# Ordering of the edge-feature products against the sort's PSUM use at the start of a four-layer GNN kernel

A Trainium2 kernel in raw Bass, reviewed for correctness before it was run.

## The reference

~~~python
import numpy as np
import jax
import jax.numpy as jnp
def _softmax(x, axis=-1):
    return jax.nn.softmax(x, axis=axis)
def _gelu(x):
    return jax.nn.gelu(x, approximate=True)
def _silu(x):
    return jax.nn.silu(x)
def _sigmoid(x):
    return jax.nn.sigmoid(x)
def _layernorm(x, axis=-1, eps=1e-05):
    m = jnp.mean(x, axis=axis, keepdims=True)
    v = jnp.var(x, axis=axis, keepdims=True)
    return (x - m) / jnp.sqrt(v + eps)
def _scatter_add(tgt, idx, src, axis=0):
    return tgt.at[idx].add(src)
def _segment_sum(src, seg, n):
    return jax.ops.segment_sum(src, seg, n)
kernel_name = 'mk_gnn_preln_d4_gnn_r16_819a9d'
def setup_inputs(seed: int=0):
    np.random.seed(seed)
    _w = jnp.asarray
    def _rec_inputs():
        import jax
        import jax.numpy as jnp
        _gk = jax.random.key(seed)
        x = -0.0001006 + 1 * jax.random.normal(jax.random.fold_in(_gk, 1), (6250, 96), jnp.float32)
        src = jax.random.randint(jax.random.fold_in(_gk, 2), (100000,), 0, 6250, jnp.int32)
        dst = jnp.minimum((6250 * jax.random.uniform(jax.random.fold_in(_gk, 3), (100000,)) ** 2.0).astype(jnp.int32), 99999)
        _o = jnp.argsort(dst, stable=True)
        src = src[_o]
        dst = dst[_o]
        edge_attr_32 = 0.000196303 + 1.00016 * jax.random.normal(jax.random.fold_in(_gk, 12), (100000, 32), jnp.float32)
        edge_type_8 = jax.random.randint(jax.random.fold_in(_gk, 14), (100000,), 0, 8, jnp.int32)
        return (x, src, dst, edge_attr_32, edge_type_8)
    x, src, dst, edge_attr_32, edge_type_8 = _rec_inputs()
    def _L0_gnn_setup():
        import jax, jax.numpy as jnp
        import numpy as np
        N_NODES = 3125
        N_EDGES = 50000
        IN_DIM = 96
        OUT_DIM = 96
        EDGE_DIM = 32
        BN_EPS = 1e-05
        key = jax.random.key(seed)
        ks = jax.random.split(key, 12)
        x = jax.random.normal(ks[0], (N_NODES, IN_DIM), dtype=jnp.float32)
        edge_index = jax.random.randint(ks[1], (2, N_EDGES), 0, N_NODES, dtype=jnp.int64)
        edge_attr = jax.random.normal(ks[2], (N_EDGES, EDGE_DIM), dtype=jnp.float32)
        We = jax.random.normal(ks[3], (EDGE_DIM, IN_DIM), dtype=jnp.float32) / np.sqrt(EDGE_DIM)
        be = jnp.zeros((IN_DIM,), dtype=jnp.float32)
        W1 = jax.random.normal(ks[4], (IN_DIM, OUT_DIM), dtype=jnp.float32) / np.sqrt(IN_DIM)
        b1 = jnp.zeros((OUT_DIM,), dtype=jnp.float32)
        W2 = jax.random.normal(ks[5], (OUT_DIM, OUT_DIM), dtype=jnp.float32) / np.sqrt(OUT_DIM)
        b2 = jnp.zeros((OUT_DIM,), dtype=jnp.float32)
        gamma = jnp.ones((OUT_DIM,), dtype=jnp.float32)
        beta = jnp.zeros((OUT_DIM,), dtype=jnp.float32)
        return {'x': x, 'edge_index': edge_index, 'edge_attr': edge_attr, 'We': We, 'be': be, 'W1': W1, 'b1': b1, 'W2': W2, 'b2': b2, 'gamma': gamma, 'beta': beta}
    _L0_gnn_all = _L0_gnn_setup()
    _L0_gnn_in = {k: v for k, v in _L0_gnn_all.items() if k in ('We', 'be', 'W1', 'b1', 'W2', 'b2', 'gamma', 'beta')}
    del _L0_gnn_all
    def _L1_gnn_setup():
        import jax, jax.numpy as jnp
        import numpy as np
        N_NODES = 3125
        def gcn_conv(x, src, dst, W, b, n):
            ones = jnp.ones(src.shape[0], dtype=x.dtype)
            deg = jax.ops.segment_sum(ones, dst, num_segments=n) + jnp.asarray(1.0, x.dtype)
            dinv = jax.lax.rsqrt(deg)
            h = x @ W
            norm = dinv[src] * dinv[dst]
            msg = h[src] * norm[:, None]
            out = jax.ops.segment_sum(msg, dst, num_segments=n)
            out = out + h * (dinv * dinv)[:, None] + b
            return out
        key = jax.random.key(seed)
        ks = jax.random.split(key, 9)
        C, D_T = (96, 384)
        E = 50000
        x = jax.random.normal(ks[0], (N_NODES, C), dtype=jnp.float32)
        edge_index = jax.random.randint(ks[1], (2, E), 0, N_NODES, dtype=jnp.int64)
        t_emb = jax.random.normal(ks[2], (1, D_T), dtype=jnp.float32)
        s = 1.0 / np.sqrt(C)
        W1 = jax.random.uniform(ks[3], (C, C), jnp.float32, -s, s)
        b1 = jnp.zeros((C,), jnp.float32)
        W2 = jax.random.uniform(ks[4], (C, C), jnp.float32, -s, s)
        b2 = jnp.zeros((C,), jnp.float32)
        st = 1.0 / np.sqrt(D_T)
        We = jax.random.uniform(ks[5], (D_T, C), jnp.float32, -st, st)
        be = jax.random.uniform(ks[6], (C,), jnp.float32, -st, st)
        return {'x': x, 'edge_index': edge_index, 't_emb': t_emb, 'W1': W1, 'b1': b1, 'W2': W2, 'b2': b2, 'We': We, 'be': be}
    _L1_gnn_all = _L1_gnn_setup()
    _L1_gnn_in = {k: v for k, v in _L1_gnn_all.items() if k in ('t_emb', 'W1', 'b1', 'W2', 'b2', 'We', 'be')}
    del _L1_gnn_all
    def _L2_gnn_setup():
        import jax, jax.numpy as jnp
        import numpy as np
        N_NODES = 3125
        N_EDGES = 50000
        H_DIM = 96
        N_RELS = 8
        N_BASES = 8
        SUBMAT = H_DIM // N_BASES
        N_LAYERS = 2
        key = jax.random.key(seed)
        k1, k2, k3, k4, k5, k6 = jax.random.split(key, 6)
        h = jax.random.normal(k1, (N_NODES, H_DIM), dtype=jnp.float32)
        weights = jax.random.normal(k2, (N_LAYERS, N_RELS, N_BASES, SUBMAT, SUBMAT), dtype=jnp.float32) * 0.1
        loop_w = jax.random.normal(k3, (N_LAYERS, H_DIM, H_DIM), dtype=jnp.float32) * 0.1
        bias = jnp.zeros((N_LAYERS, H_DIM), dtype=jnp.float32)
        src = jax.random.randint(k4, (N_EDGES,), 0, N_NODES, dtype=jnp.int64)
        dst = jax.random.randint(k5, (N_EDGES,), 0, N_NODES, dtype=jnp.int64)
        etype = jax.random.randint(k6, (N_EDGES,), 0, N_RELS, dtype=jnp.int64)
        return {'h': h, 'weights': weights, 'loop_w': loop_w, 'bias': bias, 'src': src, 'dst': dst, 'etype': etype}
    _L2_gnn_all = _L2_gnn_setup()
    _L2_gnn_in = {k: v for k, v in _L2_gnn_all.items() if k in ('weights', 'loop_w', 'bias')}
    del _L2_gnn_all
    def _L3_gnn_setup():
        import jax, jax.numpy as jnp
        import numpy as np
        K = 10
        ALPHA = 0.1
        BETA = 0.9
        N_NODES = 3125
        N_EDGES = 50000
        D_FEAT = 96
        key = jax.random.key(seed)
        k1, k2, k3 = jax.random.split(key, 3)
        x = jax.random.normal(k1, (N_NODES, D_FEAT), dtype=jnp.float32)
        row = jax.random.randint(k2, (N_EDGES,), 0, N_NODES, dtype=jnp.int64)
        col = jax.random.randint(k3, (N_EDGES,), 0, N_NODES, dtype=jnp.int64)
        edge_index = jnp.stack([row, col], axis=0)
        return {'x': x, 'edge_index': edge_index}
    _L3_gnn_all = _L3_gnn_setup()
    _L3_gnn_in = {k: v for k, v in _L3_gnn_all.items() if k in ()}
    del _L3_gnn_all
    return {'x': x, 'src': src, 'dst': dst, 'edge_attr_32': edge_attr_32, 'edge_type_8': edge_type_8, 'L0_gnn_We': _L0_gnn_in['We'], 'L0_gnn_be': _L0_gnn_in['be'], 'L0_gnn_W1': _L0_gnn_in['W1'], 'L0_gnn_b1': _L0_gnn_in['b1'], 'L0_gnn_W2': _L0_gnn_in['W2'], 'L0_gnn_b2': _L0_gnn_in['b2'], 'L0_gnn_gamma': _L0_gnn_in['gamma'], 'L0_gnn_beta': _L0_gnn_in['beta'], 'L1_gnn_t_emb': _L1_gnn_in['t_emb'], 'L1_gnn_W1': _L1_gnn_in['W1'], 'L1_gnn_b1': _L1_gnn_in['b1'], 'L1_gnn_W2': _L1_gnn_in['W2'], 'L1_gnn_b2': _L1_gnn_in['b2'], 'L1_gnn_We': _L1_gnn_in['We'], 'L1_gnn_be': _L1_gnn_in['be'], 'L2_gnn_weights': _L2_gnn_in['weights'], 'L2_gnn_loop_w': _L2_gnn_in['loop_w'], 'L2_gnn_bias': _L2_gnn_in['bias']}
def reference(x, src, dst, edge_attr_32, edge_type_8, L0_gnn_We, L0_gnn_be, L0_gnn_W1, L0_gnn_b1, L0_gnn_W2, L0_gnn_b2, L0_gnn_gamma, L0_gnn_beta, L1_gnn_t_emb, L1_gnn_W1, L1_gnn_b1, L1_gnn_W2, L1_gnn_b2, L1_gnn_We, L1_gnn_be, L2_gnn_weights, L2_gnn_loop_w, L2_gnn_bias):
    import jax
    import jax.numpy as jnp
    def _L0_gnn_ref(x, edge_index, edge_attr, We, be, W1, b1, W2, b2, gamma, beta):
        import jax, jax.numpy as jnp
        import numpy as np
        N_NODES = 3125
        N_EDGES = 50000
        IN_DIM = 96
        OUT_DIM = 96
        EDGE_DIM = 32
        BN_EPS = 1e-05
        src = edge_index[0]
        dst = edge_index[1]
        msg = jax.nn.relu(x[src] + edge_attr @ We + be)
        aggr = jax.ops.segment_sum(msg, dst, num_segments=x.shape[0])
        h = x + aggr
        h = jax.nn.relu(h @ W1 + b1) @ W2 + b2
        mean = jnp.mean(h, axis=0)
        var = jnp.mean(jnp.square(h - mean), axis=0)
        h = (h - mean) * jax.lax.rsqrt(var + BN_EPS) * gamma + beta
        return jax.nn.relu(h)
    def _L1_gnn_ref(x, edge_index, t_emb, W1, b1, W2, b2, We, be):
        import jax, jax.numpy as jnp
        import numpy as np
        N_NODES = 3125
        def gcn_conv(x, src, dst, W, b, n):
            ones = jnp.ones(src.shape[0], dtype=x.dtype)
            deg = jax.ops.segment_sum(ones, dst, num_segments=n) + jnp.asarray(1.0, x.dtype)
            dinv = jax.lax.rsqrt(deg)
            h = x @ W
            norm = dinv[src] * dinv[dst]
            msg = h[src] * norm[:, None]
            out = jax.ops.segment_sum(msg, dst, num_segments=n)
            out = out + h * (dinv * dinv)[:, None] + b
            return out
        src, dst = (edge_index[0], edge_index[1])
        n = x.shape[0]
        h = gcn_conv(x, src, dst, W1, b1, n)
        h = h + jax.nn.silu(t_emb @ We + be)
        h = jax.nn.silu(gcn_conv(h, src, dst, W2, b2, n))
        return x + h
    def _L2_gnn_ref(h, weights, loop_w, bias, src, dst, etype):
        import jax, jax.numpy as jnp
        import numpy as np
        N_NODES = 3125
        N_EDGES = 50000
        H_DIM = 96
        N_RELS = 8
        N_BASES = 8
        SUBMAT = H_DIM // N_BASES
        N_LAYERS = 2
        N, D = h.shape
        L, R, B, S, _ = weights.shape
        E = src.shape[0]
        in_deg = jax.ops.segment_sum(jnp.ones((E,), dtype=h.dtype), dst, num_segments=N)
        node_norm = jnp.where(in_deg > 0, 1.0 / jnp.maximum(in_deg, 1.0), 0.0)
        edge_norm = node_norm[dst][:, None]
        for l in range(L):
            xb = h.reshape(N, B, S)
            transformed = jnp.einsum('nbi,rbio->rnbo', xb, weights[l]).reshape(R, N, D)
            msg = transformed[etype, src] * edge_norm
            agg = jax.ops.segment_sum(msg, dst, num_segments=N)
            h_new = agg + h @ loop_w[l] + bias[l]
            h = jax.nn.relu(h_new) if l < L - 1 else h_new
        return h
    def _L3_gnn_ref(x, edge_index):
        import jax, jax.numpy as jnp
        import numpy as np
        K = 10
        ALPHA = 0.1
        BETA = 0.9
        N_NODES = 3125
        N_EDGES = 50000
        D_FEAT = 96
        n = x.shape[0]
        row, col = (edge_index[0], edge_index[1])
        ones = jnp.ones((edge_index.shape[1],), dtype=x.dtype)
        deg_row = jnp.maximum(jax.ops.segment_sum(ones, row, num_segments=n), 1.0)
        deg_col = jnp.maximum(jax.ops.segment_sum(ones, col, num_segments=n), 1.0)
        w = jax.lax.rsqrt(deg_row[row] * deg_col[col])
        def spmm(feat):
            msg = feat[col] * w[:, None]
            return jax.ops.segment_sum(msg, row, num_segments=n)
        h = x
        out = h
        for _ in range(K):
            out = spmm(out) * BETA + h * ALPHA
        theta = BETA ** K + ALPHA * sum((BETA ** i for i in range(K)))
        return out / jnp.asarray(theta, dtype=x.dtype)
    edge_index = jnp.stack([src, dst])
    h = jnp.maximum(_layernorm(x, axis=-1), 0.0)
    x = x + _L0_gnn_ref(h, edge_index, edge_attr_32, L0_gnn_We, L0_gnn_be, L0_gnn_W1, L0_gnn_b1, L0_gnn_W2, L0_gnn_b2, L0_gnn_gamma, L0_gnn_beta)
    h = jnp.maximum(_layernorm(x, axis=-1), 0.0)
    x = x + _L1_gnn_ref(h, edge_index, L1_gnn_t_emb, L1_gnn_W1, L1_gnn_b1, L1_gnn_W2, L1_gnn_b2, L1_gnn_We, L1_gnn_be)
    h = jnp.maximum(_layernorm(x, axis=-1), 0.0)
    x = x + _L2_gnn_ref(h, L2_gnn_weights, L2_gnn_loop_w, L2_gnn_bias, src, dst, edge_type_8)
    h = jnp.maximum(_layernorm(x, axis=-1), 0.0)
    x = x + _L3_gnn_ref(h, edge_index)
    return x
_drawn_inputs = setup_inputs
def setup_inputs(seed=0):
    import zlib
    import numpy as np
    out = dict(_drawn_inputs(seed))
    spreads = {'L0_gnn_be': (0.0, 0.1),
     'L0_gnn_b1': (0.0, 2.0),
     'L0_gnn_b2': (0.0, 2.0),
     'L0_gnn_gamma': (1.0, 0.2),
     'L0_gnn_beta': (0.0, 0.1),
     'L1_gnn_b1': (0.0, 0.365),
     'L1_gnn_b2': (0.0, 0.1),
     'L2_gnn_bias': (0.0, 0.1)}
    factors = {'L1_gnn_be': 8.0}
    for name, (base, spread) in spreads.items():
        noise = np.random.default_rng([zlib.crc32(name.encode()), seed]).standard_normal(out[name].shape)
        drawn = base * np.exp(spread * noise) if base else spread * noise
        out[name] = jnp.asarray(drawn.astype(out[name].dtype))
    for name, factor in factors.items():
        out[name] = (out[name] * factor).astype(out[name].dtype)
    return out
~~~

## The kernel before

This version failed with a data race:

~~~text
PsumBankConflict: PSUM bank conflict (core 0): PE WRITE(bank3) and the earlier Activation READ(bank3) both use PSUM bank 3, partitions 0-31, and nothing orders them: the earlier instruction is Activation instruction #21 and engine PE is only synchronized with Activation instructions through #18. Two engines may not access one 2048-byte PSUM bank within the same 32-partition quadrant at the same time, reads included and whether or not their bytes overlap (here partitions 0-127 on Activation and 0-127 on PE): the bank is one single-ported RAM per partition and the hardware does not arbitrate. On trn2 the NEFF runs to completion and NRT reports TRAINIUM_NC_ERROR_TYPE_PSUM_COLLISION (NRT_EXEC_COMPLETED_WITH_ERR, code 1004), a colliding read can return corrupted data and a colliding Activation or DVE write is mostly dropped; measured for every pairing of a PE write, an Activation read or write and a DVE read or write in one block, clean across quadrants and across banks. Order the two with a semaphore wait, or put them on different banks. (neuron-cc's scheduler fences such pairs, in a pass concourse does not run; Tile serializes the accesses to each PSUM bank.)
Prior Instruction I-2680 : ACT TensorCopy out=[dt.float32@staged_records_set+4104:[[4736, 128], [100, 3], [1, 96]]] in=[dt.float32@bank3_set:[[512, 128], [1, 288]]]  update:S[ea_used]++1
[cut]
~~~

Parts that the change does not touch are left out, as marked.

~~~python
import concourse.bass as bass
from concourse import mybir
from contextlib import ExitStack
F32, I32 = mybir.dt.float32, mybir.dt.int32
F16, F8, U8 = mybir.dt.float16, mybir.dt.float8e4, mybir.dt.uint8
ALU, ACT = mybir.AluOpType, mybir.ActivationFunctionType
X = mybir.AxisListType.X
P = 128
N, D, E = 6250, 96, 100000
NB = -(-N // P)
LAST = N - (NB - 1) * P
W = NB * D
ED = 32
RELS, BASES = 8, 8
SUB = D // BASES
T_DIM = 384
STEPS = 10
ALPHA, BETA = 0.1, 0.9
THETA = BETA ** STEPS + ALPHA * sum(BETA ** i for i in range(STEPS))
EC = E // P
ER = E - EC * P
ECP = EC + 1
CH = 71
NCH = EC // CH
assert NCH * CH == EC and NCH % 2 == 1
MC = 11
MCH = EC // MC
RING_S = 4
assert MCH * MC == EC and MCH % RING_S == RING_S - 1
GT = 8
SLOTS = 4
T = 832
assert T >= E // P + NB and T % (GT * SLOTS) == 0
ROUNDS = T // (GT * SLOTS)
PADT = GT
GROUPS = T // GT
RW = 4 + D
RS = D + 1
SW = 2
BANK = 512
CB = BANK // D
NQ = -(-NB // CB)
NT = -(-NB // 4)
CONSTS = 8
ZEROS = 20
WEIGHTS = 4 + 2 * (BASES + 2) + 4 + 4 + 4 + 2
SB = 7
SG = NB // SB
assert SG * SB == NB and SG == 7
GC = SB * P
PG = 2
HALF = GC // 2
PC = PG * GC
RING = 4
MOST = 16
ZS = 64.0
# ... lines 57 to 69 left out
def build(nc, x, src, dst, edge_attr_32, edge_type_8, L0_gnn_We, L0_gnn_be, L0_gnn_W1, L0_gnn_b1,
# ... lines 71 to 73 left out
    with ctx:
        ctx.enter_context(nc.allow_non_contiguous_dma("small weights, transposed on the way"))
        def sb(name, shape, dt=F32):
            return ctx.enter_context(nc.sbuf_tensor(name, shape, dt))
        def sem(name):
            return ctx.enter_context(nc.semaphore(name))
        rec_dst = nc.dram_tensor("rec_dst", (P * T, RW), I32).ap()
        rec_src = nc.dram_tensor("rec_src", (P * T, SW), I32).ap()
        table = nc.dram_tensor("node_table", (P * NB, D), F32).ap()
        table_rel = nc.dram_tensor("relation_table", (P * NB * RELS, D), F32).ap()
        table_rows = table.rearrange("(p b) f -> p (b f)", p=P)
        table_rel_rows = table_rel.rearrange("(p b r) f -> p b (r f)", p=P, b=NB)
        counts = nc.dram_tensor("edge_counts", (SG, P, NB * GC), U8).ap()
# ... lines 87 to 104 left out
        def work(k, dt=F32):
# ... lines 106 to 108 left out
            return v.bitcast(dt) if dt != F32 else v
        assert 6 * ECP <= W and RING_S * MC * ED + 2 * ECP <= NB * P
        ints = {"src": work(0, I32), "dst": work(1, I32), "type": work(2, I32)}
        blk = {"src": work(3), "dst": work(4)}
# ... lines 113 to 121 left out
        STAGE = 4736
# ... lines 123 to 141 left out
        col_no = bytes_of(stage_f, rel_bytes, PC, F16)
        assert rel_bytes + PC * 2 <= STAGE * 4 and RING_S * MC * RW <= STAGE
        over = sb("over_16", [P, NB * 4])
        slot_bytes = SB * GC
# ... lines 146 to 204 left out
        banks = [ctx.enter_context(nc.psum_tensor(f"bank{i}", [P, BANK], F32)) for i in range(8)]
# ... lines 206 to 228 left out
        ea_out = sem("ea_out")
        ea_used = sem("ea_used")
        staged = sem("staged")
        scattered = [sem(f"scattered{i}") for i in range(RING_S)]
# ... lines 233 to 306 left out
        def blocks(a, q=None, n=CB):
            v = a[:, :].rearrange("p (b f) -> p b f", f=D)
            return v if q is None else v[:, q * n:min(NB, (q + 1) * n), :]
        def by_node(s, lo=0, hi=NB):
            return s[:, lo:hi].unsqueeze(2).broadcast_to([P, hi - lo, D])
# ... lines 312 to 319 left out
        FIRST = {"L0": 0, "L1a": ROUNDS, "L1b": 2 * ROUNDS, "L2a": 3 * ROUNDS, "L2b": 4 * ROUNDS}
# ... lines 321 to 323 left out
        def _(sp):
# ... lines 325 to 331 left out
            def load_ea(slot, at, read):
                if read is not None:
                    sp.wait_ge(ea_read, read)
                sp.dma_start(ea_in[:, slot, :], ea_cols[:, bass.ds(at, MC * ED)]).then_inc(ea_arrived[slot], 16)
# ... lines 336 to 513 left out
        def _(act):
# ... lines 515 to 518 left out
            def keep_edges(slot, n, scattered_before=None):
                act.wait_ge(ea_read, n + 1)
                nc.scalar.copy(eaT[:, 0:2 * P], edge_T[:, 0:2 * P])
                nc.scalar.copy(eaT[0:3 * ED, 2 * P:3 * P], edge_T[0:3 * ED, 2 * P:3 * P]).then_inc(ea_kept, 1)
                if scattered_before is not None:
                    act.wait_ge(scattered[slot], scattered_before)
                act.wait_ge(ea_out, n + 1)
                for k in range(3):
                    m = min(4, MC - 4 * k)
                    last = nc.scalar.copy(stage[:, slot, 4 * k:4 * k + m, 4:RW].bitcast(F32),
                                          edge_out[k][:, 0:m * D].rearrange("p (c f) -> p c f", f=D))
                last.then_inc(ea_used, 1)
            def put_together(slot, at_col):
                nc.scalar.copy(stage[:, slot, :, 0:1], srow[:, bass.ds(at_col, MC)].unsqueeze(2))
                nc.scalar.copy(stage[:, slot, :, 1:2], rrow[:, bass.ds(at_col, MC)].unsqueeze(2))
                nc.scalar.copy(stage[:, slot, :, 2:3].bitcast(F32), dloc[:, bass.ds(at_col, MC)].unsqueeze(2))
                nc.scalar.copy(stage[:, slot, :, 3:4].bitcast(F32), sloc[:, bass.ds(at_col, MC)].unsqueeze(2))
                nc.scalar.copy(stage_pos[:, slot, :], record_row[:, bass.ds(at_col, MC)]).then_inc(staged, 1)
            act.wait_ge(memset_done, 1)
            for n in range(RING_S):
                keep_edges(n, n)
            act.wait_ge(pos_ready, 1)
            for n in range(RING_S):
                put_together(n, n * MC)
            with act.Fori(0, MCH // RING_S - 1) as i:
                for slot in range(RING_S):
                    n = RING_S * (i + 1) + slot
                    keep_edges(slot, n, (i + 1) * (16 * MC))
                    put_together(slot, n * MC)
            for slot in range(MCH % RING_S):
                n = MCH - MCH % RING_S + slot
                keep_edges(slot, n, MCH // RING_S * (16 * MC))
                put_together(slot, n * MC)
            act.wait_ge(ea_read, MCH + 1)
            nc.scalar.copy(eaT[0:ED, 0:ER], edge_T[0:ED, 0:ER]).then_inc(ea_kept, 1)
            act.wait_ge(scattered[RING_S - 1], 16 * MC * (MCH // RING_S))
            act.wait_ge(ea_out, MCH + 1)
            nc.scalar.copy(stage[0:ER, RING_S - 1, 0, 4:RW].bitcast(F32), edge_out[0][0:ER, 0:D])
            nc.scalar.copy(stage[0:ER, RING_S - 1, 0, 0:1], srow[0:ER, EC:ECP])
            nc.scalar.copy(stage[0:ER, RING_S - 1, 0, 1:2], rrow[0:ER, EC:ECP])
            nc.scalar.copy(stage[0:ER, RING_S - 1, 0, 2:3].bitcast(F32), dloc[0:ER, EC:ECP])
            nc.scalar.copy(stage[0:ER, RING_S - 1, 0, 3:4].bitcast(F32), sloc[0:ER, EC:ECP]).then_inc(last_staged, 1)
            act.sem_inc(rec_free, SLOTS)
            with act.Fori(0, ROUNDS) as it:
                for g in range(SLOTS):
                    G = it * SLOTS + g
                    act.wait_ge(rec_arrived[g], 16 * (it + 1))
                    t0 = G * GT
                    nc.scalar.copy(row_src[:, bass.ds(t0, GT)], rec_in[:, g, :, 0])
                    nc.scalar.copy(row_rel[:, bass.ds(t0, GT)], rec_in[:, g, :, 1])
                    nc.scalar.copy(loc_dst[:, bass.ds(t0, GT)], rec_in[:, g, :, 2].bitcast(F32))
                    nc.scalar.copy(src_col[:, bass.ds(t0, GT)], rec_in[:, g, :, 3].bitcast(F32))
                    act.wait_ge(pre_ready, G + 1)
                    nc.scalar.activation(rows[:, g, :, 0:D], rows[:, g, :, 0:D], ACT.Relu).then_inc(msg_ready, 1)
            def keep_transposed(n):
                for q in range(NT):
                    act.wait_ge(hT_ps[n], q + 1)
                    w = min(4, NB - 4 * q) * P
                    nc.scalar.copy(hT[:, q * BANK:q * BANK + w], tbank[q % 2][0:D, 0:w]).then_inc(hT_sb[n], 1)
            keep_transposed(0)
            for q in range(NT):
                w = min(4, NB - 4 * q) * P
                at_q = slice(q * BANK, q * BANK + w)
                act.wait_ge(mlp_ps, q + 1)
                nc.scalar.activation(hT[:, at_q], part[q % 2][0:D, 0:w], ACT.Relu, bias=cols[:, 0:1]).then_inc(mlp_hid, 1)
                act.wait_ge(mlp_ps2, q + 1)
                nc.scalar.activation(hT[:, at_q], part[2 + q % 2][0:D, 0:w], ACT.Identity, bias=cols[:, 1:2]).then_inc(mlp_out, 1)
            act.wait_ge(bn_in, 1)
            nc.scalar.sqrt(bcol[:, 0:1], bcol[:, 0:1]).then_inc(bn_std, 1)
            act.wait_ge(bn_ready, 1)
            for q in range(NT):
                w = min(4, NB - 4 * q) * P
                at_q = slice(q * BANK, q * BANK + w)
                nc.scalar.activation(hT[:, at_q], hT[:, at_q], ACT.Relu, bias=bcol[:, 2:3],
                                     scale=bcol[:, 1:2]).then_inc(bn_out, 1)
            act.wait_ge(t_pre, 1)
            nc.scalar.activation(t_sig[:, :], t_row[:, :], ACT.Sigmoid).then_inc(t_act, 1)
            act.wait_ge(root_in, 1)
            nc.scalar.sqrt(factors[:, :, :], factors[:, :, :]).then_inc(root_out, 1)
            std(2)
            for f in range(4):
                act.sem_inc(counts_out[f], 16)
            act.sem_inc(checked, 1)
            def keep_sums(first, tiles):
                with act.Fori(0, ROUNDS) as it:
                    for g in range(SLOTS):
                        of, after = blocks_of(act, tiles, it * (SLOTS * GT) + g * GT)
                        of = of + after
                        for j in range(GT):
                            n = (first + it) * (SLOTS * GT) + g * GT + j
                            with act.If(of[j + 1] != of[j + 2]):
                                act.wait_ge(rows_free, n + SLOTS * GT + 1)
                                act.sem_inc(act_begun, 1)
                                nc.scalar.copy(acc[:, bass.ds(of[j + 1] * D, D)], summed).then_inc(kept, 1)
                                act.wait_ge(kept, n + 2)
                                act.sem_inc(act_begun, 1)
                            with act.Else():
                                act.sem_inc(kept, 1)
            def keep_counts(first, f):
                groups = min(PG, SG - f * PG)
                with act.Fori(0, ROUNDS) as it:
                    for g in range(SLOTS):
                        t0 = it * (SLOTS * GT) + g * GT
                        of, after = blocks_of(act, tiles_dst, t0)
                        of = of + after
                        for j in range(GT):
                            t, n, b = t0 + j, t0 + j + f * T, of[j + 1]
                            with act.If(b != of[j + 2]):
                                act.wait_ge(oh_free, n + RING + 1)
                                act.wait_ge(checked, n + 1)
                                act.sem_inc(act_begun, 1)
                                nc.scalar.copy(acc[:, bass.ds(b * D, D)], summed)
                                for i in range(2 * groups):
                                    last = nc.scalar.copy(whole_counts[:, i * HALF:(i + 1) * HALF], wide[i][:, 0:HALF])
                                last.then_inc(kept, 1)
                                act.wait_ge(kept, (first + it) * (SLOTS * GT) + g * GT + j + 2)
                                act.wait_ge(counts_out[f], (t + 1) * 16)
                                act.sem_inc(act_begun, 1)
                                nc.scalar.copy(counted[:, 0:groups * GC], whole_counts[:, 0:groups * GC],
                                               saturate=False).then_inc(packed, 1)
                                act.wait_ge(packed, n + 1)
                                to = counts[f * PG:f * PG + groups, :, bass.ds(b * GC, GC)]
                                act.dma_start(to.rearrange("g p c -> p g c"),
                                              counted[:, 0:groups * GC].bitcast(U8).rearrange("p (g c) -> p g c", g=groups)
                                              ).then_inc(counts_out[f], 16)
                                nc.scalar.activation(over_out[:, 0:groups * GC], whole_counts[:, 0:groups * GC],
                                                     ACT.Relu, bias=minus[:, 0:1],
                                                     accum_out=over[:, bass.ds(b * 4 + f, 1)]).then_inc(checked, 1)
                            with act.Else():
                                act.sem_inc(kept, 1)
                                act.sem_inc(packed, 1)
                                act.sem_inc(counts_out[f], 16)
                                act.sem_inc(checked, 1)
                act.wait_ge(counts_out[f], 16 * (T + 1))
                act.wait_ge(checked, (f + 1) * T + 1)
            keep_transposed(1)
            keep_counts(FIRST["L1a"], 0)
            keep_transposed(2)
            keep_counts(FIRST["L1b"], 1)
            act.wait_ge(silu_in, 1)
            nc.scalar.activation(acc[:, :], tab[:, :], ACT.Sigmoid).then_inc(silu_out, 1)
            std(3)
            for l, site in enumerate(("L2a", "L2b")):
                keep_transposed(3 + l)
                for b in range(NB):
                    act.wait_ge(rel_ps[l], b + 1)
                    if b >= 2:
                        act.wait_ge(rel_out[l][b % 2], 16 * (b // 2))
                    lo = (tbank if b % 2 else pbank)[0]
                    nc.scalar.copy(rel_st[:, b % 2, 0:4 * D], lo[:, 0:4 * D]).then_inc(rel_a[l], 1)
                keep_counts(FIRST[site], 2 + l)
            std(4)
            act.wait_ge(flag_ready, 1)
            over_most = act.value_load(flag[0:1, 0:1], min_val=0, max_val=1)
            with act.If(over_most == 0):
                act.sem_inc(bank_free, SB)
                with act.Fori(0, STEPS) as k:
                    with act.Fori(0, SG) as g:
                        n = k * SG + g
                        act.wait_ge(sums_used, n + 1)
                        for j in range(SB):
                            act.wait_ge(bank_done, n * SB + SB + j + 1)
                            nc.scalar.copy(sums[:, j, :], banks[j][:, 0:2 * D]).then_inc(bank_free, 1)
            with act.Else():
                def put_src(slot, at_col, waits):
                    if waits is not None:
                        act.wait_ge(s_scattered[slot], waits)
                    nc.scalar.copy(stage_src[:, slot, :, 0:1], drow[:, bass.ds(at_col, CH)].unsqueeze(2))
                    nc.scalar.copy(stage_src[:, slot, :, 1:2].bitcast(F32), sloc[:, bass.ds(at_col, CH)].unsqueeze(2))
                    nc.scalar.copy(stage_pos_src[:, slot, :], record_row[:, bass.ds(at_col, CH)]).then_inc(s_staged, 1)
                act.wait_ge(pos_ready, 2)
                put_src(0, 0, None)
                put_src(1, CH, None)
                with act.Fori(0, (NCH - 3) // 2) as i:
                    for slot in range(2):
                        put_src(slot, (2 * i + 2 + slot) * CH, (i + 1) * (16 * CH))
                put_src(0, (NCH - 1) * CH, 16 * CH * ((NCH - 1) // 2))
                act.wait_ge(s_scattered[1], 16 * CH * ((NCH - 1) // 2))
                nc.scalar.copy(stage_src[0:ER, 1, 0, 0:1], drow[0:ER, EC:ECP])
                nc.scalar.copy(stage_src[0:ER, 1, 0, 1:2].bitcast(F32), sloc[0:ER, EC:ECP]).then_inc(last_staged, 1)
                with act.Fori(0, STEPS) as k:
                    keep_sums(L3_FIRST + k * ROUNDS, tiles_dst)
        @block.tensor
        def _(pe):
            pe.sem_inc(rows_free, SLOTS * GT)
            pe.wait_ge(consts, CONSTS)
            def edge_product(slot, n, arrived):
                pe.wait_ge(ea_arrived[slot], arrived)
                for k in range(3):
                    m = min(4, MC - 4 * k) * ED
                    last = nc.tensor.transpose(edge_T[0:m, k * P:(k + 1) * P],
                                               ea_in[:, slot, 4 * k * ED:4 * k * ED + m], ident[:, :])
                last.then_inc(ea_read, 1)
            def edge_product_end(n):
                pe.wait_ge(ea_kept, n + 1)
                if not (isinstance(n, int) and n == 0):
                    pe.wait_ge(ea_used, n)
                for k in range(3):
                    m = min(4, MC - 4 * k)
                    last = nc.tensor.matmul(edge_out[k][:, 0:m * D], eaT[0:m * ED, k * P:(k + 1) * P],
                                            we_diag[0:m * ED, 0:m * D], start=True, stop=True)
                last.then_inc(ea_out, 1)
            def sort_sums(k):
                pe.wait_ge(cnt_ready, k + 1)
                nc.tensor.matmul(pbank[0][:, 0:NB], ones[:, :], cnt[:, :], start=True, stop=True)
                nc.tensor.matmul(pbank[1][:, 0:NB], before[:, :], cnt[:, :], start=True, stop=True)
                nc.tensor.matmul(tbank[0][0:NB, 0:1], cnt[:, :], ones[:, 0:1], start=True, stop=True).then_inc(tot_ready, 1)
                pe.wait_ge(tilesT_ready, k + 1)
                nc.tensor.matmul(tbank[1][0:NB, 0:1], upto[:, :], totT[:, :], start=True, stop=True).then_inc(endT_ready, 1)
                pe.wait_ge(ge_ready, k + 1)
                for half in range(2):
                    last = nc.tensor.matmul(part[half][0:1, 0:T // 2], ones[0:NB, 0:1],
                                            tile_ge[:, half * (T // 2):(half + 1) * (T // 2)], start=True, stop=True)
                last.then_inc(off_ready, 1)
            hist = pbank[0][:, 0:NB]
            def count(slot, n, columns, start=False, stop=False):
                pe.wait_ge(hist_ready, n + 1)
                for c in range(columns):
                    last = nc.tensor.matmul(hist, oh_loc[:, slot, c, :], oh_blk[:, slot, c, :],
                                            start=start and c == 0, stop=stop)
                last.then_inc(hist_used, 1)
            pe.wait_ge(weights_in, 16 * WEIGHTS)
            for n in range(RING_S):
                edge_product(n, n, 16)
                edge_product_end(n)
            sort_sums(0)
            pe.wait_ge(pos_ready, 1)
            count(0, 0, MC, start=True)
            count(1, 1, MC)
            with pe.Fori(0, MCH // RING_S - 1) as i:
                for slot in range(RING_S):
                    n = RING_S * (i + 1) + slot
                    edge_product(slot, n, (i + 2) * 16)
                    count(slot % 2, n - 2, MC)
                    edge_product_end(n)
            for slot in range(MCH % RING_S):
                n = MCH - MCH % RING_S + slot
                edge_product(slot, n, (MCH // RING_S + 1) * 16)
                count(slot % 2, n - 2, MC)
                edge_product_end(n)
            count(1, MCH - 2, MC)
            count(0, MCH - 1, MC)
            count(1, MCH, 1, stop=True)
            pe.wait_ge(ea_arrived[RING_S - 1], (MCH // RING_S + 1) * 16)
            nc.tensor.transpose(edge_T[0:ED, 0:ER], ea_in[0:ER, RING_S - 1, 0:ED], ident[0:ER, 0:ER]).then_inc(ea_read, 1)
            pe.wait_ge(ea_kept, MCH + 1)
            pe.wait_ge(ea_used, MCH)
            nc.tensor.matmul(edge_out[0][0:ER, 0:D], eaT[0:ED, 0:ER], we_diag[0:ED, 0:D], start=True,
                             stop=True).then_inc(ea_out, 1)
            def sum_tiles(g, G, tiles, t0, f=None):
                of, _ = blocks_of(pe, tiles, t0)
                halves = 0 if f is None else 2 * min(PG, SG - f * PG)
                pe.wait_ge(onehot_ready, G + 1)
                def products(j, first):
                    nc.tensor.matmul(summed_and_count, onehot[:, g % 2, j * P:(j + 1) * P], rows[:, g, j, :],
                                     start=first, stop=True, skip_group_check=True).then_inc(rows_free, 1)
                    for i in range(halves):
                        last = nc.tensor.matmul(wide[i][:, 0:HALF], rows_oh[j % RING],
                                                cols_oh[j % RING][:, i * HALF:(i + 1) * HALF], start=first,
                                                stop=True, skip_group_check=True)
                    if halves:
                        last.then_inc(oh_free, 1)
                for j in range(GT):
                    if halves:
                        pe.wait_ge(oh_ready, t0 + j + f * T + 1)
                    with pe.If(of[j + 1] != of[j]):
                        pe.wait_ge(kept, G * GT + j + 1)
                        products(j, True)
                    with pe.Else():
                        products(j, False)
            pe.wait_ge(hist_out, 1)
            pe.wait_ge(tiles_known, 1)
            with pe.Fori(0, ROUNDS) as it:
                for g in range(SLOTS):
                    G = it * SLOTS + g
                    pe.wait_ge(msg_ready, G + 1)
                    sum_tiles(g, G, tiles_dst, G * GT)
            def transpose_nodes(n, a):
                pe.wait_ge(hT_in[n], 1)
                for q in range(NT):
                    if q >= 2:
                        pe.wait_ge(hT_sb[n], q - 1)
                    for b in range(4 * q, min(NB, 4 * q + 4)):
                        last = nc.tensor.transpose(tbank[q % 2][0:D, (b - 4 * q) * P:(b - 4 * q + 1) * P],
                                                   a[:, b * D:(b + 1) * D], ident[:, :])
                    last.then_inc(hT_ps[n], 1)
            transpose_nodes(0, h)
            for q in range(NT):
                w = min(4, NB - 4 * q) * P
                at_q = slice(q * BANK, q * BANK + w)
                pe.wait_ge(hT_sb[0], NT)
                if q >= 2:
                    pe.wait_ge(mlp_out, q - 1)
                nc.tensor.matmul(part[q % 2][0:D, 0:w], w1a[:, :], hT[:, at_q], start=True, stop=True).then_inc(mlp_ps, 1)
                pe.wait_ge(mlp_hid, q + 1)
                nc.tensor.matmul(part[2 + q % 2][0:D, 0:w], w2a[:, :], hT[:, at_q], start=True, stop=True).then_inc(mlp_ps2, 1)
            for q in range(NQ):
                pe.wait_ge(bn_out, min(NT, -(-((q + 1) * CB) // 4)))
                if q >= 2:
                    pe.wait_ge(back_used, q - 1)
                for b in range(CB * q, min(NB, CB * q + CB)):
                    last = nc.tensor.transpose(pbank[q % 2][:, (b - CB * q) * D:(b - CB * q + 1) * D],
                                               hT[:, b * P:(b + 1) * P], ident[0:D, 0:D])
                last.then_inc(back_ps, 1)
            pe.wait_ge(back_used, NQ)
            for c in range(3):
                last = nc.tensor.matmul(pbank[0][:, 0:D], t_rep[:, c, :], we1[:, c, :], start=(c == 0), stop=(c == 2))
            last.then_inc(t_ps, 1)
            def project(n, w_, tn):
                for q in range(NQ):
                    pe.wait_ge(hT_sb[tn], NT)
                    if q >= 2:
                        pe.wait_ge(proj_used[n], q - 1)
                    for b in range(CB * q, min(NB, CB * q + CB)):
                        last = nc.tensor.matmul(pbank[q % 2][:, (b - CB * q) * D:(b - CB * q + 1) * D],
                                                hT[:, b * P:(b + 1) * P], w_[:, :], start=True, stop=True)
                    last.then_inc(proj_ps[n], 1)
            def sum_edges(first, tiles, f=None):
                with pe.Fori(0, ROUNDS) as it:
                    for g in range(SLOTS):
                        pe.wait_ge(gathered[g], (first + it + 1) * (16 * GT))
                        sum_tiles(g, (first + it) * SLOTS + g, tiles, it * (SLOTS * GT) + g * GT, f)
                pe.wait_ge(kept, (first + ROUNDS) * (SLOTS * GT) + 1)
            transpose_nodes(1, h)
            pe.wait_ge(t_pre, 1)
            project(0, w1b, 1)
            pe.wait_ge(proj_used[0], NQ)
            sum_edges(FIRST["L1a"], tiles_dst, 0)
            transpose_nodes(2, acc)
            project(1, w2b, 2)
            pe.wait_ge(proj_used[1], NQ)
            sum_edges(FIRST["L1b"], tiles_dst, 1)
            for l, site in enumerate(("L2a", "L2b")):
                transpose_nodes(3 + l, h)
                project(2 + l, lw[l], 3 + l)
                pe.wait_ge(proj_used[2 + l], NQ)
                for b in range(NB):
                    if b >= 2:
                        pe.wait_ge(rel_a[l], b - 1)
                        pe.wait_ge(rel_b[l], b - 1)
                    pair = tbank if b % 2 else pbank
                    for half in range(2):
                        last = nc.tensor.matmul(pair[half][:, 0:4 * D], hT[:, b * P:(b + 1) * P],
                                                rw[l][:, half * 4 * D:(half + 1) * 4 * D], start=True, stop=True)
                    last.then_inc(rel_ps[l], 1)
                pe.wait_ge(rel_a[l], NB)
                pe.wait_ge(rel_b[l], NB)
                sum_edges(FIRST[site], tiles_dst, 2 + l)
            pe.wait_ge(most_ready, 1)
            nc.tensor.matmul(banks[6][0:1, 0:1], most[:, :], ones[:, 0:1], start=True, stop=True).then_inc(most_ps, 1)
            pe.wait_ge(flag_ready, 1)
            over_most = pe.value_load(flag[0:1, 0:1], min_val=0, max_val=1)
            with pe.If(over_most == 0):
                pe.sem_inc(slot_free, SG - 1)
                pe.sem_inc(bank_done, SB)
                with pe.Fori(0, STEPS) as k:
                    with pe.Fori(0, SG) as g:
                        n = k * SG + g
                        for c in range(SG):
                            pe.wait_ge(z_ready, k * SG + c + 1)
                            pe.wait_ge(counts_in[c], (n + 1) * 16)
                            for j in range(SB):
                                if c == 0:
                                    pe.wait_ge(bank_free, n * SB + j + 1)
                                if c == 0 or j == 0:
                                    pe.sem_inc(pe_begun, 1)
                                for i in range(SB):
                                    last = nc.tensor.matmul(banks[j][:, 0:2 * D],
                                                            slots[c][:, i * GC + j * P:i * GC + (j + 1) * P],
                                                            z[:, c * SB + i, :], start=(c == 0 and i == 0),
                                                            stop=(c == SG - 1 and i == SB - 1))
                                if c == SG - 1:
                                    last.then_inc(bank_done, 1)
                            if c < SG - 1:
                                last.then_inc(slot_free, 1)
            with pe.Else():
                sort_sums(1)
                pe.wait_ge(tiles_known, 2)
                with pe.Fori(0, STEPS) as k:
                    sum_edges(L3_FIRST + k * ROUNDS, tiles_dst)
        @block.vector
        def _(dve):
            chain = Count(dve_step)
            def then(ins):
                chain.step(ins)
                dve.wait_ge(chain.sem, chain.value)
            V = nc.vector
            V.memset(xs[:, (NB - 1) * D:W], 0.0)
            V.memset(we_diag[:, :], 0.0)
            V.memset(minus[:, :], -float(MOST))
            V.memset(over[:, :], 0.0)
            V.memset(rw[0][:, :], 0.0)
            V.memset(rw[1][:, :], 0.0)
            V.memset(stage_flat[:, :], 0.0)
            V.memset(acc[:, :], 0.0).then_inc(memset_done, 1)
            dve.sem_inc(kept, 1)
            def norm(number, relu_to):
                for b in range(NB):
                    V.bn_stats(stats[:, b, :], xs[:, b * D:(b + 1) * D]).then_inc(dve_step, 1)
                chain.value = chain.value + NB
                dve.wait_ge(dve_step, chain.value)
                for b in range(NB):
                    V.bn_aggr(mv[:, b, :], stats[:, b, :]).then_inc(dve_step, 1)
                chain.value = chain.value + NB
                dve.wait_ge(dve_step, chain.value)
                V.tensor_scalar(rstd[:, :], mv[:, :, 1], 1e-5, None, ALU.add).then_inc(std_in, 1)
                then(V.tensor_tensor(blocks(relu_to), blocks(xs), by_node(mv[:, :, 0]), ALU.subtract))
                dve.wait_ge(std_out, number)
                then(V.reciprocal(rstd[:, :], rstd[:, :]))
                then(V.tensor_tensor(blocks(relu_to), blocks(relu_to), by_node(rstd), ALU.mult))
                then(V.tensor_scalar(relu_to[:, :], relu_to[:, :], 0.0, None, ALU.max))
            dve.wait_ge(x_in, 32)
            norm(1, h)
            dve.wait_ge(weights_in, 16 * WEIGHTS)
            for c in range(3):
                then(V.tensor_copy(t_rep[:, c, :], t_col[:, c:c + 1].broadcast_to([P, P])))
            def places_and_blocks(key, loc, row):
                then(V.memset(blk[key][:, EC:ECP], 2.0 * NB))
                then(V.memset(loc[:, EC:ECP], 0.0))
                for lo, hi, n in ((0, EC, P), (EC, ECP, ER)):
# ... lines 939 to 942 left out
                    then(V.tensor_scalar(loc[0:n, lo:hi], low[0:n, lo:hi], 1.0, None, ALU.add))
                    if row is not None:
                        then(V.scalar_tensor_tensor(row[0:n, lo:hi], low[0:n, lo:hi], float(NB), high[0:n, lo:hi],
                                                    ALU.mult, ALU.add))
# ... lines 947 to 992 left out
            dve.sem_inc(tiles_known, 1)
            def histogram(slot, c0, n, used):
                if used is not None:
                    dve.wait_ge(hist_used, used)
                lc = places[:, 0:P].unsqueeze(1).broadcast_to([P, n, P])
                bc = blk_no[:, 0:n * NB].rearrange("p (c b) -> p c b", c=n)
# ... lines 999 to 1020 left out
            with dve.Fori(0, ROUNDS) as it:
                for g in range(SLOTS):
                    G = it * SLOTS + g
# ... lines 1024 to 1052 left out
            def sum_edges(first, places_of, f=None):
                with dve.Fori(0, ROUNDS) as it:
                    for g in range(SLOTS):
                        t0 = it * (SLOTS * GT) + g * GT
                        make_onehot(g, (first + it) * SLOTS + g, places_of(t0))
                        if f is not None:
                            count_onehots(f, t0)
                dve.wait_ge(kept, (first + ROUNDS) * (SLOTS * GT) + 1)
                if f is not None:
                    dve.wait_ge(oh_free, (f + 1) * T + RING)
                    then(V.tensor_scalar(src_col[:, :], src_col[:, :], -float(PC), None, ALU.add))
# ... lines 1064 to 1104 left out
            def projected(n, scale, row):
                for q in range(NQ):
                    m = min(CB, NB - CB * q)
                    dve.wait_ge(proj_ps[n], q + 1)
                    p = pbank[q % 2][:, 0:m * D].rearrange("p (b f) -> p b f", f=D)
                    if scale is not None:
                        V.tensor_tensor(blocks(tab, q), p, by_node(scale, CB * q, CB * q + m), ALU.mult).then_inc(proj_used[n], 1)
                    else:
# ... lines 1113 to 1219 left out
_INS = ["x", "src", "dst", "edge_attr_32", "edge_type_8", "L0_gnn_We", "L0_gnn_be", "L0_gnn_W1", "L0_gnn_b1",
        "L0_gnn_W2", "L0_gnn_b2", "L0_gnn_gamma", "L0_gnn_beta", "L1_gnn_t_emb", "L1_gnn_W1", "L1_gnn_b1",
        "L1_gnn_W2", "L1_gnn_b2", "L1_gnn_We", "L1_gnn_be", "L2_gnn_weights", "L2_gnn_loop_w", "L2_gnn_bias"]
def kernel(**inputs):
# ... lines 1224 to 1229 left out
    for name in _INS:
        a = _np.ascontiguousarray(inputs[name])
        arrays[f"in_{name}"] = a
        args.append(nc.dram_tensor(f"in_{name}", a.shape, _mybir.dt.from_np(a.dtype), kind="ExternalInput").ap())
    args.append(nc.dram_tensor("out_x", (N, D), _mybir.dt.float32, kind="ExternalOutput").ap())
# ... lines 1235 to 1238 left out
~~~

## The change

The first `RING_S` chunks of the edge-attribute product run on the tensor engine before the counting sort, so that this work overlaps the sort's preparation on the vector engine. `edge_product_end` now receives the `ea_used` count it must wait for, or `None` for the first chunk, instead of testing the type of `n`. The tensor engine also waits until the scalar engine has copied out all four early chunks before `sort_sums(0)` reuses the PSUM banks.

~~~diff
--- before.py
+++ after.py
@@ -708,12 +708,12 @@
                     m = min(4, MC - 4 * k) * ED
                     last = nc.tensor.transpose(edge_T[0:m, k * P:(k + 1) * P],
                                                ea_in[:, slot, 4 * k * ED:4 * k * ED + m], ident[:, :])
                 last.then_inc(ea_read, 1)
-            def edge_product_end(n):
+            def edge_product_end(n, used):
                 pe.wait_ge(ea_kept, n + 1)
-                if not (isinstance(n, int) and n == 0):
-                    pe.wait_ge(ea_used, n)
+                if used is not None:
+                    pe.wait_ge(ea_used, used)
                 for k in range(3):
                     m = min(4, MC - 4 * k)
                     last = nc.tensor.matmul(edge_out[k][:, 0:m * D], eaT[0:m * ED, k * P:(k + 1) * P],
                                             we_diag[0:m * ED, 0:m * D], start=True, stop=True)
@@ -739,9 +739,10 @@
                 last.then_inc(hist_used, 1)
             pe.wait_ge(weights_in, 16 * WEIGHTS)
             for n in range(RING_S):
                 edge_product(n, n, 16)
-                edge_product_end(n)
+                edge_product_end(n, n or None)
+            pe.wait_ge(ea_used, RING_S)
             sort_sums(0)
             pe.wait_ge(pos_ready, 1)
             count(0, 0, MC, start=True)
             count(1, 1, MC)
@@ -749,14 +750,14 @@
                 for slot in range(RING_S):
                     n = RING_S * (i + 1) + slot
                     edge_product(slot, n, (i + 2) * 16)
                     count(slot % 2, n - 2, MC)
-                    edge_product_end(n)
+                    edge_product_end(n, n)
             for slot in range(MCH % RING_S):
                 n = MCH - MCH % RING_S + slot
                 edge_product(slot, n, (MCH // RING_S + 1) * 16)
                 count(slot % 2, n - 2, MC)
-                edge_product_end(n)
+                edge_product_end(n, n)
             count(1, MCH - 2, MC)
             count(0, MCH - 1, MC)
             count(1, MCH, 1, stop=True)
             pe.wait_ge(ea_arrived[RING_S - 1], (MCH // RING_S + 1) * 16)
~~~

## The check

The check is the build for the chip, then a run in the instruction-level simulator with its race detector on. The run must end, and the outputs must be finite and agree with the reference within bounds. The ways it can end:

A. it passes
B. a data race: two accesses to the same memory (SBUF, PSUM or DRAM) that nothing orders, a PSUM bank conflict among them
C. a semaphore race: a wait that different increments can meet, or an increment or clear that is not ordered with a wait and can change what the wait sees
D. deadlock or hang: instructions wait on each other for ever, whether the build finds the cycle, the simulator stops, or the run times out
E. NaN or inf turns up in an output or on the way
F. wrong values: finite, but they differ from the reference by more than the check allows
G. a read of memory that was never written or still holds another tile's data, or an access out of bounds
H. the build refuses the kernel: no space, an operand or instruction that the hardware rules do not allow, or a check of the builder such as low-precision accumulation
I. the chip stops the program with an error

## The review, before the run

**The reported race.** The staged output offset 4104 equals 3·1100 + 8·100 + 4. That is slot 3, `k = 2`, the last copy of `keep_edges(3, 3)`. Each `keep_edges` issues five copies, and `ea_kept` is raised on the second of them. After `edge_product_end(3)` the tensor engine is therefore ordered only behind the second copy of chunk 3 (#18), while #19 to #21 still read `edge_out`.

The new `pe.wait_ge(ea_used, RING_S)` needs 4. The scalar engine raises `ea_used` once per chunk on the third output copy, which is #21 for n = 3. Every PE write from `sort_sums(0)` onward is now behind it.

**Can the new wait hang?** On the scalar engine, `keep_edges(0..3)` precedes `act.wait_ge(pos_ready, 1)` and passes no `scattered_before`. It waits for `memset_done`, `ea_read` and `ea_out`, and PE supplies the last two before the new wait. No cycle.

**Prologue counts.** `n or None` gives None, 1, 2, 3. This is what the old `isinstance` test produced. All three callers pass the second argument.

**`edge_out` in the loops.** Product n waits `ea_used >= n`. The Fori covers n = 4..67 (16 trips of 4) and the tail covers 68..70. The remainder product waits `ea_used >= MCH` = 71, and exactly 71 increments occur. Safe.

**`edge_T` and `eaT`.** PE writes `edge_T` for n+1 only after `ea_kept >= n+1`. The scalar engine rewrites `eaT` only after `ea_read >= n+2`, and that transpose follows the matmuls of n in PE order. Safe.

**Sort banks after `sort_sums(0)`.** `count(0, 0)` waits `pos_ready` and then `hist_ready >= 1`, so PE is behind DVE instructions issued after `tiles_known`. Hence `edge_product(0, 4)` cannot overwrite a bank from which DVE still reads sort results. The scalar engine reads PSUM again only after the later `ea_read` and `ea_out` increments.

**SBUF hazards of the early chunks.** Any DVE write following a sort result is behind PE, and PE is now behind #21. DVE work before `cnt_ready` largely ran in the earlier version before its stop, with no complaint about `stage`, `eaT` or `ea_in`. The `stage_flat` memset is before the `acc` memset that raises `memset_done`.

**Staging ring.** Slot reuse waits `(i + 1) * (16 * MC)`. The tail and the final partial chunk wait for 17 uses: n = 0, 4, ..., 64 for slot 0 and n = 3, ..., 67 for slot 3. `put_together` follows in scalar-engine order and raises `staged` last. Safe.

**Arrivals.** The Fori waits `(i + 2) * 16`. The tail and the remainder wait 18·16, which matches the 18th load of each slot. Safe.

**Histogram.** Chunks 0 and 1 come first, then n−2 for n = 4..70, then 69, 70 and the one-column remainder 71. Buffer parity agrees throughout. Only chunk 0 starts the accumulation.

**End of the phase.** The last scalar read of `edge_out[0]` raises no `ea_used`. PE next writes sums only after `msg_ready`, which comes from a later scalar instruction, so that read is ordered.

**Semaphore ambiguity.** `ea_used` has one producer, incrementing in program order. The added wait cannot be met by a different increment.

**Shapes and numerics.** Product shapes are unchanged: 384, 384 and 288 columns, each within one bank. Integer copies stay far below 2^24.

**Least trusted place.** The bank assignment is left out. `hist = pbank[0]` stays open as an accumulator while `edge_T` and `edge_out` are written with `start=True`. If they shared a bank, the Trainium skill's PSUM page says the start would clear the accumulation bits over the whole bank, and `count` would also collide with scalar reads. The interleaving looks designed around separate banks, but no visible line proves it. Later phases were not reached by the failing run, though this change leaves them alone.

Chances: A 0.73, B 0.12, C 0.02, D 0.03, E 0.01, F 0.04, G 0.02, H 0.02, I 0.01.

Forecast: A.

## The result

The version passed the check.

## Why

**What the runs decide.** The version before the change failed in this phase, and the version after it passed. The new `used` argument leaves the counts as they were. `n or None` gives None, 1, 2, 3 in the prologue. In the Fori and the tail, `n` starts at 4 and 68, so the old test for zero never fired there. The only new ordering is `pe.wait_ge(ea_used, RING_S)` before `sort_sums(0)`, so that line removed the conflict.

**Why the old order was short by three instructions.** The message names Activation #21, which writes `staged_records_set+4104`. That is 3·1100 + 8·100 + 4: slot 3, `k = 2`, the last copy of `keep_edges(3, 3)`. PE was synchronized through #18.

In each `keep_edges`, three output copies follow the copy that raises `ea_kept`, so #18 is that copy for chunk 3. `edge_product_end(3)` waits for `ea_kept` 4 and `ea_used` 3, and nothing made PE wait for the last three reads. `ea_used` 4 is raised by `last.then_inc(ea_used, 1)` on #21 itself, which is the order the new wait supplies.

**Which write collided.** The message gives bank 3 and PE partitions 0-127, but not the instruction. In `sort_sums`, only the two `pbank` matmuls span 128 partitions. `hist = pbank[0]` is written in `count` while the scalar engine may still be reading the previous chunk's `edge_out`. The clean run argues against a bank shared there, so `pbank[1]` is the likely party. The message puts `edge_out[2]` on bank 3; the bank that `pbank[1]` has is not printed.

**Why the wait does not hang.** On PE it stands after `edge_product_end(3, 3)`, whose matmuls raise `ea_out` to 4, and before `sort_sums(0)`. On the scalar engine the copy that raises `ea_used` to 4 stands before `act.wait_ge(pos_ready, 1)`. PE waits for a copy whose inputs PE has already issued.

**Slips that would have broken it** (none of them run):
- A wait for `RING_S - 1` is already met by `edge_product_end(3, 3)` and orders nothing new.
- A wait on `ea_kept` at `RING_S` reaches only #18, as before.
- A wait for 5 would hang. Chunk 4's product stands after the wait on PE, so the fifth increment could never come.
- The same wait placed after `sort_sums(0)` would leave its first `pbank` matmuls, the likely reported write among them, unordered.

**The later products.** Product n waits `ea_used >= n` for n = 4 to 70, and the remainder waits 71. The scalar engine raises it 4 + 64 + 3 = 71 times. `edge_T` is rewritten only after `ea_kept` covers the chunk before it. `eaT` is rewritten only after a later transpose, which PE issues behind the earlier matmuls.

**Not settled.** L3 has two branches chosen by `over_most`. Which one the check's data took is not shown, so `sort_sums(1)` in the Else branch may not have run. How close the outputs came to the bounds is not shown either.

## On a chip

The pass covers ordering as the simulator's detector sees it and values on the check's data; no chip run is shown. The Trainium skill's "ScalarE: Activation LUTs" page gives error budgets per function for generating the tables, the loosest for sqrt (it measured at most 58 ULP on inputs in [1, 2)), and this kernel uses `nc.scalar.sqrt` for its normalization factors, so accuracy on a chip would need its own measurement.

## The review in hindsight

The forecast was right. The deciding step was decoding the offset 4104 into slot 3, `k = 2`, and counting five copies per `keep_edges` with `ea_kept` on the second. That showed why the old order ended at #18 and why `ea_used` at 4 covers #21. The second step was checking that this fourth increment stands before `act.wait_ge(pos_ready, 1)` on the scalar engine, which closed the hang.

The doubt about `hist`, `edge_T` and `edge_out` sharing a bank was fair, since the bank assignment lies in lines left out. The clean run speaks against it: such sharing would set `count` or the transposes against scalar reads that no wait orders.

## What to carry to other kernels

When one set of PSUM banks passes from one phase to another, check that the new writer waits, directly or through other engines, on a semaphore raised by the last read of the old phase or by a later compute instruction or drain of the same engine, on each engine that reads the banks, and not only on one raised earlier in the same group of copies. A check kept inside a loop protects each trip from the one before it and may leave the last trip open to whatever follows. When adding such a wait, count that the last increment it needs stands before any wait on the other engine that depends on work after it. The Trainium skill's "PSUM — Partial Sum Buffer" page asks for this order by bank and 32-partition quadrant, reads included.
